# A change to a kernel

A Trainium2 kernel in raw Bass. Each change is traced through the code before it is run; then its result is given, and at the end why.

## The inputs

From the reference program:

~~~python
kernel_name = 'mk_adaln_d1_jaxref_r8_3aa023'
~~~

The reference program's inputs, by name, type and shape:

~~~text
L0_attn_x: float32 [4, 1024, 256]
L0_attn_Wk: float32 [256, 256]
L0_attn_bk: float32 [256]
L0_attn_Wv: float32 [256, 256]
L0_attn_bv: float32 [256]
L0_attn_Wr: float32 [256, 256]
L0_attn_br: float32 [256]
L0_attn_Wo: float32 [256, 256]
L0_attn_bo: float32 [256]
L0_attn_tmk: float32 [1, 1, 256]
L0_attn_tmv: float32 [1, 1, 256]
L0_attn_tmr: float32 [1, 1, 256]
L0_attn_time_decay: float32 [256]
L0_attn_time_first: float32 [256]
L0_ffn_gate_w: float32 [8, 256]
L0_ffn_Wg: float32 [8, 256, 64]
L0_ffn_Wu: float32 [8, 256, 64]
L0_ffn_Wd: float32 [8, 64, 256]
L0_ffn_sWg: float32 [256, 128]
L0_ffn_sWu: float32 [256, 128]
L0_ffn_sWd: float32 [128, 256]
L0_c: float32 [4, 256]
L0_wmod: float32 [256, 1536]
~~~

## The kernel

This version passes the check below. Parts that the changes do not touch are left out, as marked.

~~~python
from collections import namedtuple
from contextlib import ExitStack
import concourse.bass as bass
from concourse import mybir
ALU = mybir.AluOpType
ACT = mybir.ActivationFunctionType
AX = mybir.AxisListType
F32 = mybir.dt.float32
F32R = mybir.dt.float32r
P = 128
B, T, H = 4, 1024, 256
KH = H // P
CH = 512
TT = CH // P
NC = B * T // CH
E, M = 8, 64
NP = E * M // P
NB = NP + 1
EPS = 1e-5
START = -1e30
K, V, R, O = range(4)
NROWS = 26
EXP_SET = "natural_log_exp_and_others"
SILU_SET = "silu_and_others"
Chunk = namedtuple("Chunk", "n batch half")
def chunk(n):
    return Chunk(n, n // 2, n % 2) if 0 <= n < NC else None
def of_chunk(emit):
# ... lines 29 to 32 left out
def adaln_rwkv_moe(nc, x, Wk, bk, Wv, bv, Wr, br, Wo, bo, tmk, tmv, tmr, time_decay, time_first,
# ... lines 34 to 36 left out
    with ExitStack() as ctx:
        def sb(name, shape, dt=F32):
            return ctx.enter_context(nc.sbuf_tensor(name, shape, dt))
        def sem(name):
            return ctx.enter_context(nc.semaphore(name))
        ident = sb("ident", [P, P])
        sel = sb("sel", [2 * E, NP, P], F32R)
        prio = sb("prio", [P, TT, E])
        small = sb("small", [P, 3, TT])
        rows = sb("rows", [NROWS, P])
        cols = sb("cols", [P, NROWS])
        condT = sb("condT", [P, 2 * B])
        decay = sb("decay", [P, KH])
        fall = sb("fall", [P, KH])
        minus_tf = sb("minus_tf", [P, KH])
        half_br = sb("half_br", [P, KH])
        modc = sb("modc", [P, 4, KH, B])
# ... lines 54 to 57 left out
        WT = sb("WT", [P, 4, KH, H])
# ... lines 59 to 61 left out
        rest = sb("rest", [P, 3 * KH])
        w_up_h = sb("w_up_h", [P, KH, 2, NB * P], F32R)
        w_up_l = sb("w_up_l", [P, KH, 2, NB * P], F32R)
# ... lines 65 to 85 left out
        pool_n = sb("pool_n", [P, 2 * KH * CH])
        pool_g = sb("pool_g", [P, NB * CH])
        act = sb("act", [P, NB, CH])
        wmod_sb = pool_x[:, :].rearrange("p (k q) -> p k q", k=KH)
        x1 = [pool_x[:, h * TT * H:(h + 1) * TT * H].rearrange("p (t h) -> p t h", t=TT) for h in range(2)]
        x1.append(x1_third[:, :, :])
        h2 = pool_x[:, 2 * TT * H:].rearrange("p (k n) -> p k n", k=KH)
        w_nat = pool_n[:, :].rearrange("p (w a h) -> p w a h", w=4, a=KH)
        num = pool_n[:, 0:KH * CH].rearrange("p (k n) -> p k n", k=KH)
        den = pool_n[:, KH * CH:].rearrange("p (k n) -> p k n", k=KH)
        w_up = pool_g[:, :].rearrange("p (k g n) -> p k g n", k=KH, g=2)
        sg = pool_g[:, :].rearrange("p (e n) -> p e n", e=NB)
        sel_f = tmp[0:2 * E, 0, :].rearrange("p (i n) -> p i n", i=NP)
        rec = arg[:, 0, :, :]
        rw = num
        mm = [ctx.enter_context(nc.psum_tensor(f"mm{i}", [P, CH], F32)) for i in range(4)]
        yo = [ctx.enter_context(nc.psum_tensor(f"yo{i}", [P, CH], F32)) for i in range(2)]
        tp = ctx.enter_context(nc.psum_tensor("tp", [P, CH], F32))
        cb = ctx.enter_context(nc.psum_tensor("cb", [P, CH], F32))
        comb_bank = {1: cb, 2: cb, 3: cb, 4: tp}
        UP_BANK = (0, 1, 2, 3, 0, 3, 0, 1, 2, 0)
        PROJECT_BANK = (1, 2, 3, 1, 2, 3)
        MODS = (0, 1, 3, 4, 2, 5)
# ... lines 109 to 119 left out
                self.pool_step = sem(f"{name}_pool_step")
                self.rstd_done = sem(f"{name}_rstd_done")
                self.xn_done = sem(f"{name}_xn_done")
                self.turned = sem(f"{name}_turned")
                self.h_done = sem(f"{name}_h_done")
        norm1, norm2 = Norm("n1"), Norm("n2")
        rows_in, mod_in, mod2_in, sq_in, up_in, dn_in, gw_in = (
            sem(n) for n in ("rows_in", "mod_in", "mod2_in", "sq_in", "up_in", "dn_in", "gw_in"))
        consts_done, ident_done, sel_done = sem("consts_done"), sem("ident_done"), sem("sel_done")
        cols_turned, cols_done, cond_done, fall_done, consts2_done = (
            sem(n) for n in ("cols_turned", "cols_done", "cond_done", "fall_done", "consts2_done"))
        modc_mm, modc_done, gates_step, gates_done = (
            sem(n) for n in ("modc_mm", "modc_done", "gates_step", "gates_done"))
        w_turned, wt_done, gwt_done = sem("w_turned"), sem("wt_done"), sem("gwt_done")
        up_hi_done, up_lo_done = sem("up_hi_done"), sem("up_lo_done")
        x_loaded = [sem(f"x_loaded{h}") for h in range(2)]
# ... lines 136 to 146 left out
        bb_done = sem("bb_done")
        aa_done = sem("aa_done")
        part_done = sem("part_done")
# ... lines 150 to 173 left out
        prod_done = sem("prod_done")
        act_done = sem("act_done")
        down_mm = sem("down_mm")
        yT_done = sem("yT_done")
        down_turned = sem("down_turned")
        x2_done = sem("x2_done")
        col = {n: cols[:, 2 * B + KH * i:2 * B + KH * (i + 1)]
               for i, n in enumerate(("tmk", "tmv", "tmr", "bk", "bv", "br", "td", "tf", "bo"))}
        mix_cols = (col["tmk"], col["tmv"], col["tmr"])
        bias_cols = (col["bk"], col["bv"])
        ROUTE_STEPS = 18
        N_CONSTS2 = 4
        block = ctx.enter_context(nc.Block())
        def wait(eng, s, value):
            if value > 0:
                eng.wait_ge(s, value)
        @block.sync
        def _(sp):
            def load(c):
                wait(sp, x1_done, 2 * (c.n - 1))
                sp.dma_start(x_in[c.half][:, :, :], x_chunks[c.n]).then_inc(x_loaded[c.half], 16)
            def store(c):
                sp.wait_ge(x2_done, 2 * (c.n + 1))
                sp.dma_start(out_chunks[c.n], x1[c.n % 3][:, :, :]).then_inc(stored[c.n % 3], 16)
            load(chunk(0))
            for kc in range(KH):
                sp.dma_start(wmod_sb[:, kc, 0:2 * H], wmod[kc * P:(kc + 1) * P, 0:2 * H]).then_inc(mod_in, 16)
            for kc in range(KH):
                sp.dma_start(wmod_sb[:, kc, 2 * H:], wmod[kc * P:(kc + 1) * P, 2 * H:]).then_inc(mod2_in, 16)
            load(chunk(1))
            sp.dma_start(gw[:, :], gate_w).then_inc(gw_in, 16)
            for kc in range(KH):
                for g, (routed, shared) in enumerate(((Wg, sWg), (Wu, sWu))):
                    sp.dma_start(w_up[:, kc, g, P:].rearrange("p (e m) -> p e m", m=M),
                                 routed[:, kc * P:(kc + 1) * P, :].rearrange("e p m -> p e m")).then_inc(up_in, 16)
                    sp.dma_start(w_up[:, kc, g, 0:P], shared[kc * P:(kc + 1) * P, :]).then_inc(up_in, 16)
            sp.dma_start(w_dn[:, 1:, :], Wd.rearrange("(i e) m h -> (e m) i h", e=2)).then_inc(dn_in, 16)
            sp.dma_start(w_dn[:, 0, :], sWd).then_inc(dn_in, 16)
            load(chunk(2))
            for n in range(NC - 1):
# ... lines 214 to 217 left out
            for k in range(2):
                sp.wait_ge(x2_done, 2 * last.n + k + 1)
                sp.dma_start(out_chunks[last.n][:, 2 * k:2 * k + 2, :], x1[last.n % 3][:, 2 * k:2 * k + 2, :]
                             ).then_inc(stored[last.n % 3], 16)
            for h in range(3):
                sp.wait_ge(stored[h], 16 * len([n for n in range(NC) if n % 3 == h])
                           + (16 if last.n % 3 == h else 0))
        @block.gpsimd
        def _(pool):
            nc.gpsimd.memset(ident[:, :], 0.0).then_inc(consts_done, 1)
            nc.gpsimd.memset(sel_f[:, :, :], 0.0).then_inc(consts_done, 1)
            nc.gpsimd.memset(small[:, 0, :], EPS).then_inc(consts_done, 1)
            nc.gpsimd.memset(small[:, 1, :], -0.5).then_inc(consts_done, 1)
            nc.gpsimd.memset(small[:, 2, :], 0.0).then_inc(consts_done, 1)
            pool.wait_ge(consts_done, 5)
            nc.gpsimd.affine_select(out=ident[:, :], in_=ident[:, :], compare_op=ALU.not_equal, fill=1.0,
                                    base=0, pattern=[[-1, P]], channel_multiplier=1).then_inc(ident_done, 1)
            for part in range(2):
                wait(pool, sel_done, part)
                nc.gpsimd.affine_select(
                    out=sel_f[:, :, :].rearrange("p i (e m) -> p i e m", m=M),
# ... lines 239 to 241 left out
            def rstd(norm, c):
                wait(pool, norm.mv_done, TT * (c.n + 1))
                wait(pool, norm.xn_done, TT * c.n)
                nc.gpsimd.tensor_tensor(norm.ve[:, :], norm.mv[:, :, 1], small[:, 0, :], ALU.add
                                        ).then_inc(norm.pool_step, 1)
                pool.wait_ge(norm.pool_step, 3 * c.n + 1)
                nc.gpsimd.tensor_tensor(norm.rstd[:, :], norm.ve[:, :], small[:, 1, :], ALU.pow
                                        ).then_inc(norm.pool_step, 1)
                pool.wait_ge(norm.pool_step, 3 * c.n + 2)
                nc.gpsimd.tensor_tensor(norm.mr[:, :], norm.mv[:, :, 0], norm.rstd[:, :], ALU.mult
                                        ).then_inc(norm.pool_step, 1)
                pool.wait_ge(norm.pool_step, 3 * c.n + 3)
                nc.gpsimd.tensor_tensor(norm.shift[:, :], small[:, 2, :], norm.mr[:, :], ALU.subtract
                                        ).then_inc(norm.rstd_done, 1)
            rstd(norm1, chunk(0))
            rstd(norm1, chunk(1))
            for kc in range(KH):
                for gu in range(2):
                    pool.wait_ge(up_hi_done, 2 * kc + gu + 1)
                    nc.gpsimd.tensor_tensor(w_up_l[:, kc, gu, :], w_up[:, kc, gu, :],
                                            w_up_h[:, kc, gu, :].bitcast(F32), ALU.subtract
                                            ).then_inc(up_lo_done, 1)
            for n in range(NC):
                rstd(norm2, chunk(n))
                if chunk(n + 2):
                    rstd(norm1, chunk(n + 2))
        @block.scalar
        def _(ac):
            def normalise(norm, src, c):
                ac.wait_ge(norm.rstd_done, c.n + 1)
                wait(ac, norm.turned, KH * c.n)
# ... lines 273 to 276 left out
            @of_chunk
            def normalise1(c):
                normalise(norm1, x_in[c.half], c)
            @of_chunk
            def normalise2(c):
                normalise(norm2, x1[c.n % 3], c)
            def mod_of(n, kc, c):
                return modc[:, n, kc, c.batch:c.batch + 1]
            @of_chunk
            def affine1(c, kc):
                src = (tp, cb)[kc] if c.n == 0 else tp
                ac.wait_ge(norm1.turned, KH * c.n + kc + 1)
                wait(ac, mixed_done, 3 * KH * c.n)
                if c.n == 0:
                    ac.wait_ge(modc_done, 2)
                scale, shift = mod_of(1, kc, c), mod_of(0, kc, c)
                last = nc.scalar.activation(hT[c.half][:, kc, 1:CH + 1], src[:, :], ACT.Identity,
                                            bias=shift, scale=scale)
                if c.half == 0:
                    last = nc.scalar.activation(hT[1][:, kc, 0:1], src[:, CH - 1:CH], ACT.Identity,
                                                bias=shift, scale=scale)
                last.then_inc(norm1.h_done, 1)
            @of_chunk
            def affine2(c, kc):
# ... lines 301 to 308 left out
            @of_chunk
            def add_bias(c, j):
                w, kc = divmod(j, KH)
                ac.wait_ge(kvr_mm, 3 * KH * c.n + j + 1)
                nc.scalar.activation(kv[:, w, kc, :], mm[PROJECT_BANK[j]][:, :], ACT.Identity,
                                     bias=bias_cols[w][:, kc:kc + 1]).then_inc(kv_done, 1)
            @of_chunk
            def part_mix(c, w):
                if w == 0:
                    wait(ac, kvr_mm, 3 * KH * c.n)
                for kc in range(KH):
                    if w == 0:
                        ac.wait_ge(norm1.h_done, KH * c.n + kc + 1)
                    nc.scalar.activation(mixed[:, w, kc, :], hT[c.half][:, kc, 0:CH], ACT.Identity,
                                         scale=rest[:, KH * w + kc:KH * w + kc + 1]).then_inc(part_mixed, 1)
            def fall_of(c, j, h, sign, bias):
                ac.wait_ge(gain_done, KH * c.n + h + 1)
# ... lines 326 to 328 left out
            def state_falls(c, h):
                fall_of(c, 1, h, -1.0, decay)
                fall_of(c, 0, h, 1.0, fall)
            @of_chunk
            def state_exponentials(c, h):
                for n, j in enumerate((1, 0)):
                    ac.wait_ge(relu_done, 4 * KH * c.n + 2 * h + n + 1)
                    nc.scalar.activation(arg[:, j, h, :], arg[:, j, h, :], ACT.Exp, scale=-1.0
                                         ).then_inc(exp_done, 1)
# ... lines 338 to 343 left out
            def output_exponential(c, j):
                ac.wait_ge(relu_done, 4 * KH * c.n + KH * (j + 1))
                nc.scalar.activation(arg[:, j, :, :], arg[:, j, :, :], ACT.Exp, scale=-1.0).then_inc(exp_done, 1)
            @of_chunk
            def reciprocal_seed(c):
                ac.wait_ge(den_done, c.n + 1)
                nc.scalar.activation(rec, den, ACT.Ln).then_inc(ln_done, 1)
                ac.wait_ge(ln_done, c.n + 1)
                nc.scalar.activation(rec, rec, ACT.Exp, scale=-1.0).then_inc(rec_done, 1)
            @of_chunk
            def tanh_r(c):
                for kc in range(KH):
                    ac.wait_ge(kvr_mm, 3 * KH * c.n + 2 * KH + kc + 1)
                    nc.scalar.activation(sgm[:, kc, :], mm[PROJECT_BANK[4 + kc]][:, :], ACT.Tanh, scale=0.5,
                                         bias=half_br[:, kc:kc + 1]).then_inc(sgm_done, 1)
            @of_chunk
            def silu(c, e):
                ac.wait_ge(up_mm, 2 * (NB * c.n + e) + 1)
                nc.scalar.activation(sg[:, e, :], mm[UP_BANK[2 * e]][:, :], ACT.Silu).then_inc(silu_done, 1)
            @of_chunk
            def attn_out(c, oc):
                ac.wait_ge(attn_mm, KH * c.n + oc + 1)
                if c.n == 0:
                    ac.wait_ge(gates_done, 1)
                nc.scalar.activation(oT[:, oc, :], yo[oc][:, :], ACT.Identity,
                                     scale=gates[:, 0, oc, c.batch:c.batch + 1],
                                     bias=gate_bo[:, oc, c.batch:c.batch + 1]).then_inc(oT_done, 1)
# ... lines 371 to 376 left out
            def logits_out(c):
                ac.wait_ge(lgT_mm, c.n + 1)
                nc.scalar.activation(lgT[:, :], cb[0:2 * E, :], ACT.Identity).then_inc(lgT_done, 1)
            @of_chunk
            def gap_out(c):
                ac.wait_ge(gap_done, c.n + 1)
                nc.scalar.activation(r1[:, 3, :], r1[:, 2, :], ACT.Tanh, scale=0.5).then_inc(gap_tanh, 1)
            @of_chunk
            def comb_out(c):
                ac.wait_ge(comb_turned, c.n + 1)
                nc.scalar.activation(combT[:, :], cb[0:2 * E, :], ACT.Identity).then_inc(combT_done, 1)
            def split_up():
                ac.wait_ge(up_in, 8 * 16)
                for kc in range(KH):
                    for gu in range(2):
                        nc.scalar.activation(w_up_h[:, kc, gu, :], w_up[:, kc, gu, :], ACT.Identity
                                             ).then_inc(up_hi_done, 1)
            def step(n):
                before, prev, cur, nxt = (chunk(n + d) for d in (-2, -1, 0, 1))
                normalise1(nxt)
                affine2(prev, 0)
                affine2(prev, 1)
                reciprocal_seed(cur)
                affine1(nxt, 0)
                nc.scalar.preload_act_table_set(SILU_SET)
                tanh_r(cur)
                affine1(nxt, 1)
                if n == 0:
                    split_up()
                silu(prev, 0)
                logits_out(prev)
                part_mix(nxt, 0)
                down_out(before, 0)
                silu(prev, 1)
                part_mix(nxt, 1)
# ... lines 412 to 427 left out
                state_exponentials(nxt, 1)
                add_bias(nxt, 3)
                output_falls(nxt)
                normalise2(cur)
                output_exponential(nxt, 2)
                output_exponential(nxt, 3)
            for r0, src in ((0, cond), (8, tmk), (10, tmv), (12, tmr), (14, bk), (16, bv), (18, br),
                            (20, time_decay), (22, time_first)):
                n = src.shape[0]
                ac.dma_start(rows[r0:r0 + n, :], src).then_inc(rows_in, 16)
            ac.dma_start(rows[24:26, :], bo.rearrange("(a h) -> a h", h=P)).then_inc(rows_in, 16)
            for w, src in enumerate((Wk, Wv, Wr, Wo)):
                ac.dma_start(w_nat[:, w, :, :], src.rearrange("(a p) h -> p a h", p=P)).then_inc(sq_in, 16)
            nc.scalar.preload_act_table_set(SILU_SET)
            ac.wait_ge(cols_done, 1)
            nc.scalar.activation(condT[:, :], cols[:, 0:2 * B], ACT.Silu).then_inc(cond_done, 1)
            nc.scalar.preload_act_table_set(EXP_SET)
            nc.scalar.activation(fall[:, :], col["td"], ACT.Exp).then_inc(fall_done, 1)
            ac.wait_ge(consts2_done, N_CONSTS2)
            for kc in range(KH):
                affine1(chunk(0), kc)
            for w in range(3):
                part_mix(chunk(0), w)
# ... lines 451 to 459 left out
            output_exponential(chunk(0), 2)
            output_exponential(chunk(0), 3)
            ac.wait_ge(w_turned, 5)
            for dst in (gw_hl[:, :, 0:E], gwT[:, :, :]):
                nc.scalar.activation(dst, cb[:, 0:KH * E].rearrange("p (k e) -> p k e", k=KH),
                                     ACT.Identity).then_inc(gwt_done, 1)
            for n in range(NC + 2):
                step(n)
        @block.tensor
        def _(pe):
            def turn(norm, c, kc, dst):
                for t in range(TT):
                    last = nc.tensor.transpose(dst[:, t * P:(t + 1) * P], norm.xn[:, t, kc * P:(kc + 1) * P],
                                               ident[:, :])
                last.then_inc(norm.turned, 1)
            @of_chunk
            def turn1(c, kc):
                if kc == 0:
                    pe.wait_ge(norm1.xn_done, TT * (c.n + 1))
                    if c.n >= 2:
                        pe.wait_ge(norm2.h_done, KH * (c.n - 2) + 1)
                else:
                    pe.wait_ge(norm1.h_done, KH * c.n + 1)
                turn(norm1, c, kc, tp)
            @of_chunk
            def turn2(c):
                pe.wait_ge(norm2.xn_done, TT * (c.n + 1))
                if c.n:
                    pe.wait_ge(act_done, NP * c.n)
                else:
                    pe.wait_ge(norm1.h_done, KH * 2)
                turn(norm2, c, 0, tp)
                turn(norm2, c, 1, cb)
            @of_chunk
            def project(c, parts):
                for j in parts:
                    w, oc = divmod(j, KH)
                    if oc == 0:
                        pe.wait_ge(mixed_done, 3 * KH * c.n + KH * (w + 1))
                        if c.n == 0:
                            pe.wait_ge(wt_done, w + 1)
                    if j == 5:
                        pe.wait_ge(kv_done, 4 * c.n + 3)
                    elif c.n >= 2:
                        pe.wait_ge(*((prod_done, NB * (c.n - 2) + 1), (silu_done, NB * (c.n - 2) + 2),
                                     (prod_done, NB * (c.n - 2) + 3), (prod_done, NB * (c.n - 2) + 4),
                                     (silu_done, NB * (c.n - 2) + 5))[j])
                    elif j >= 3:
                        pe.wait_ge(kv_done, 4 * c.n + j - 2)
                    elif c.n == 1:
                        pe.wait_ge(*((kv_done, 4), (sgm_done, 1), (sgm_done, 2))[j])
                    for kc in range(KH):
                        last = nc.tensor.matmul(mm[PROJECT_BANK[j]][:, :], WT[:, w, kc, oc * P:(oc + 1) * P],
                                                mixed[:, w, kc, :], start=(kc == 0), stop=(kc == KH - 1))
                    last.then_inc(kvr_mm, 1)
            @of_chunk
            def attn(c):
                pe.wait_ge(rw_done, c.n + 1)
                if c.n == 0:
                    pe.wait_ge(wt_done, 4)
                    pe.wait_ge(gwt_done, 2)
                    pe.wait_ge(gates_done, 1)
                elif c.n == 1:
                    pe.wait_ge(x1_done, 2)
                else:
                    pe.wait_ge(yT_done, KH * (c.n - 1))
                for oc in range(KH):
                    for kc in range(KH):
                        last = nc.tensor.matmul(yo[oc][:, :], WT[:, O, kc, oc * P:(oc + 1) * P], rw[:, kc, :],
                                                start=(kc == 0), stop=(kc == KH - 1))
                    last.then_inc(attn_mm, 1)
# ... lines 531 to 617 left out
            def down(c, oc):
                if oc == 0:
                    pe.wait_ge(act_done, NP * (c.n + 1))
                    pe.wait_ge(prod_done, NB * (c.n + 1))
                    if c.n == 0:
                        pe.wait_ge(dn_in, 32)
                if c.n == NC - 1:
                    pe.wait_ge(x2_done, 2 * c.n - 1 + oc)
# ... lines 626 to 637 left out
            def step(n):
# ... lines 639 to 642 left out
                turn1(nxt, 1)
                logits(prev)
                up(prev, 2)
                up(prev, 3)
                turn_logits(prev)
                up(prev, 4)
                attn(cur)
                project(nxt, (0, 1))
                up(prev, 5)
                turn_down(before)
                up(prev, 6)
                turn_comb(prev)
                up(prev, 7)
                spread_comb(prev, 1)
# ... lines 657 to 668 left out
            def modulation(parts):
                for n, q in parts:
                    for oc in range(KH):
                        for kc in range(KH):
                            at = (n * KH + oc) * B
                            last = nc.tensor.matmul(
                                yo[0][:, at:at + B], wmod_sb[:, kc, q * H + oc * P:q * H + (oc + 1) * P],
                                condT[:, :].rearrange("p (b k) -> p k b", k=KH)[:, kc, :],
                                start=(kc == 0), stop=(kc == KH - 1))
                last.then_inc(modc_mm, 1)
            def turn_square(w, dst):
                for kc in range(KH):
                    for oc in range(KH):
                        last = nc.tensor.transpose(dst[:, kc * H + oc * P:kc * H + (oc + 1) * P],
                                                   w_nat[:, w, oc, kc * P:(kc + 1) * P], ident[:, :])
                last.then_inc(w_turned, 1)
            pe.wait_ge(ident_done, 1)
            pe.wait_ge(rows_in, 10 * 16)
            nc.tensor.transpose(mm[0][:, 0:NROWS], rows[:, :], ident[0:NROWS, 0:NROWS]).then_inc(cols_turned, 1)
            pe.wait_ge(cond_done, 1)
            pe.wait_ge(mod_in, 2 * 16)
            mods = list(enumerate(MODS))
            modulation(mods[:2])
            pe.wait_ge(norm1.xn_done, TT)
            turn(norm1, chunk(0), 0, tp)
            turn(norm1, chunk(0), 1, cb)
            pe.wait_ge(sq_in, 4 * 16)
            turn_square(K, mm[2])
            turn_square(V, mm[3])
            turn_square(R, yo[1])
            project(chunk(0), range(6))
            pe.wait_ge(mod2_in, 2 * 16)
            modulation(mods[2:])
            turn_square(O, yo[1])
            pe.wait_ge(gw_in, 16)
            for kc in range(KH):
                last = nc.tensor.transpose(cb[:, kc * E:(kc + 1) * E],
# ... lines 706 to 710 left out
        def _(ve):
            def stats(norm, src, c, ready):
                wait(ve, norm.rstd_done, c.n)
                wait(ve, ready[0], ready[1])
                for t in range(TT):
                    nc.vector.bn_stats(norm.stats[:, t, :], src[:, t, :]).then_inc(norm.bn_done, 1)
                ve.wait_ge(norm.bn_done, TT * (c.n + 1))
                nc.vector.memset(pace[:, :], 0.0)
                for t in range(TT):
                    nc.vector.bn_aggr(norm.mv[:, t, :], norm.stats[:, t, :]).then_inc(norm.mv_done, 1)
            @of_chunk
            def stats1(c):
                stats(norm1, x_in[c.half], c, (x_loaded[c.half], 16 * (c.batch + 1)))
            @of_chunk
            def mix(c, w):
                for kc in range(KH):
                    ve.wait_ge(part_mixed, 3 * KH * c.n + KH * w + kc + 1)
                    nc.vector.scalar_tensor_tensor(
                        out=mixed[:, w, kc, :], in0=hT[c.half][:, kc, 1:CH + 1],
                        scalar=mix_cols[w][:, kc:kc + 1], in1=mixed[:, w, kc, :],
                        op0=ALU.mult, op1=ALU.add).then_inc(mixed_done, 1)
            @of_chunk
            def scan_max(c, h):
                if h == 0:
                    if c.half:
                        nc.vector.tensor_copy(state[:, :, :, 0:1], state[:, :, :, CH:CH + 1]).then_inc(seed_done, 1)
                    else:
                        nc.vector.memset(state[:, 0, :, 0:1], START)
                        nc.vector.memset(state[:, 1:3, :, 0:1], 0.0).then_inc(seed_done, 1)
                    ve.wait_ge(seed_done, c.n + 1)
                ve.wait_ge(kv_done, 4 * c.n + h + 1)
                nc.vector.tensor_tensor_scan(state[:, 0, h, 1:CH + 1],
                                             decay[:, h:h + 1].to_broadcast([P, CH]),
                                             kv[:, K, h, :], state[:, 0, h, 0:1], ALU.add, ALU.max
                                             ).then_inc(pp_done, 1)
                ve.wait_ge(pp_done, KH * c.n + h + 1)
                nc.vector.tensor_tensor(tmp[:, h, :], kv[:, K, h, :], state[:, 0, h, 0:CH],
                                        ALU.subtract).then_inc(gain_done, 1)
# ... lines 749 to 751 left out
            def scan_sums(c, h):
                ve.wait_ge(kv_done, 4 * c.n + KH + h + 1)
                ve.wait_ge(exp_done, 6 * c.n + 2 * h + 1)
                nc.vector.tensor_tensor(ev[:, h, :], arg[:, 1, h, :], kv[:, V, h, :], ALU.mult
                                        ).then_inc(ev_done, 1)
                ve.wait_ge(exp_done, 6 * c.n + 2 * h + 2)
                nc.vector.tensor_tensor_scan(state[:, 2, h, 1:CH + 1], arg[:, 0, h, :], arg[:, 1, h, :],
                                             state[:, 2, h, 0:1], ALU.mult, ALU.add).then_inc(bb_done, 1)
                ve.wait_ge(ev_done, KH * c.n + h + 1)
                nc.vector.tensor_tensor_scan(state[:, 1, h, 1:CH + 1], arg[:, 0, h, :], ev[:, h, :],
                                             state[:, 1, h, 0:1], ALU.mult, ALU.add).then_inc(aa_done, 1)
            @of_chunk
            def out_sums(c, n):
                if n == 0:
                    ve.wait_ge(exp_done, 6 * c.n + 5)
                    ve.wait_ge(bb_done, KH * (c.n + 1))
                    nc.vector.tensor_tensor(den, e1_out, bb_prev, ALU.mult).then_inc(part_done, 1)
                elif n == 1:
                    ve.wait_ge(exp_done, 6 * c.n + 6)
                    ve.wait_ge(part_done, 3 * c.n + 1)
                    nc.vector.tensor_tensor(den, den, e2_out, ALU.add).then_inc(den_done, 1)
                elif n == 2:
                    ve.wait_ge(aa_done, KH * (c.n + 1))
                    wait(ve, attn_mm, KH * c.n)
                    nc.vector.tensor_tensor(num, e1_out, aa_prev, ALU.mult).then_inc(part_done, 1)
                elif n == 3:
                    nc.vector.tensor_tensor(ev[:, :, :], e2_out, v_all, ALU.mult).then_inc(part_done, 1)
                else:
                    ve.wait_ge(part_done, 3 * c.n + 3)
                    nc.vector.tensor_tensor(num, num, ev[:, :, :], ALU.add).then_inc(num_done, 1)
            @of_chunk
            def divide(c, n):
                if n == 0:
                    ve.wait_ge(rec_done, c.n + 1)
                    nc.vector.tensor_tensor(tmp[:, :, :], den, rec, ALU.mult).then_inc(newton_done, 1)
                elif n == 1:
                    ve.wait_ge(num_done, c.n + 1)
                    nc.vector.tensor_tensor(ev[:, :, :], num, rec, ALU.mult).then_inc(newton_done, 1)
                elif n == 2:
                    ve.wait_ge(newton_done, 3 * c.n + 2)
                    nc.vector.scalar_tensor_tensor(out=num, in0=tmp[:, :, :], scalar=2.0, in1=ev[:, :, :],
                                                   op0=ALU.subtract, op1=ALU.mult).then_inc(newton_done, 1)
                else:
                    ve.wait_ge(newton_done, 3 * c.n + 3)
                    ve.wait_ge(sgm_done, KH * (c.n + 1))
                    nc.vector.scalar_tensor_tensor(out=rw, in0=sgm[:, :, :], scalar=1.0, in1=num,
                                                   op0=ALU.add, op1=ALU.mult).then_inc(rw_done, 1)
            @of_chunk
            def residual1(c, k):
                if k == 0:
                    wait(ve, stored[c.n % 3], 16 * (c.n // 3))
                ve.wait_ge(attn_turned, 2 * c.n + k + 1)
                nc.vector.tensor_tensor(
                    x1[c.n % 3][:, 2 * k:2 * k + 2, :], yo[k][:, :].rearrange("p (t h) -> p t h", t=2),
                    x_in[c.half][:, 2 * k:2 * k + 2, :], ALU.add).then_inc(x1_done, 1)
# ... lines 807 to 818 left out
            def route(c, first, end):
# ... lines 820 to 822 left out
                V = nc.vector
# ... lines 824 to 882 left out
            def weigh(c, e):
                ve.wait_ge(comb_mm, NP * c.n + e)
                ve.wait_ge(prod_done, NB * c.n + e + 1)
                nc.vector.tensor_tensor(act[:, e, :], comb_bank[e][:, :], sg[:, e, :], ALU.mult).then_inc(act_done, 1)
            @of_chunk
            def stats2(c):
                stats(norm2, x1[c.n % 3], c, (x1_done, 2 * (c.n + 1)))
            def step(n):
                before, prev, cur, nxt, after = (chunk(n + d) for d in (-2, -1, 0, 1, 2))
                divide(cur, 0)
                divide(cur, 1)
                divide(cur, 2)
                divide(cur, 3)
                mix(nxt, 0)
# ... lines 897 to 924 left out
                out_sums(nxt, 4)
            for e in range(E):
                nc.vector.memset(prio[:, :, e], float(E - e))
            nc.vector.memset(hT[0][:, :, 0:1], 0.0)
            ve.wait_ge(sel_done, 2)
            nc.vector.tensor_copy(sel[:, :, :], sel_f[:, :, :])
            ve.wait_ge(cols_turned, 1)
            nc.vector.tensor_copy(cols[:, :], mm[0][:, 0:NROWS]).then_inc(cols_done, 1)
            stats1(chunk(0))
            ve.wait_ge(cols_done, 1)
            nc.vector.tensor_scalar(rest[:, :], cols[:, 2 * B:2 * B + 3 * KH], -1.0, 1.0, ALU.mult, ALU.add
                                    ).then_inc(consts2_done, 1)
            nc.vector.tensor_scalar(minus_tf[:, :], col["tf"], -1.0, None, ALU.mult).then_inc(consts2_done, 1)
            nc.vector.tensor_scalar(half_br[:, :], col["br"], 0.5, None, ALU.mult).then_inc(consts2_done, 1)
            ve.wait_ge(norm1.rstd_done, 1)
            for t in range(TT):
                nc.vector.tensor_scalar(norm1.xn[:, t, :], x_in[0][:, t, :], norm1.rstd[:, t:t + 1],
                                        norm1.shift[:, t:t + 1], ALU.mult, ALU.add).then_inc(norm1.xn_done, 1)
            ve.wait_ge(fall_done, 1)
            nc.vector.tensor_scalar(decay[:, :], fall[:, :], -1.0, None, ALU.mult).then_inc(consts2_done, 1)
            def modulation(n):
                nc.vector.tensor_scalar(modc[:, n, :, :],
                                        yo[0][:, n * KH * B:(n + 1) * KH * B].rearrange("p (k b) -> p k b", b=B),
                                        float(n % 2), None, ALU.add).then_inc(modc_done, 1)
            def square(w, src):
                ve.wait_ge(w_turned, w + 1)
                nc.vector.tensor_scalar(WT[:, w, :, :], src[:, :].rearrange("p (k h) -> p k h", k=KH),
                                        -0.5 if w == O else 1.0, None, ALU.mult).then_inc(wt_done, 1)
            ve.wait_ge(modc_mm, 1)
            modulation(0)
            modulation(1)
            square(K, mm[2])
            square(V, mm[3])
            mix(chunk(0), 0)
            square(R, yo[1])
            mix(chunk(0), 1)
            mix(chunk(0), 2)
            ve.wait_ge(consts2_done, N_CONSTS2)
            scan_max(chunk(0), 0)
            scan_max(chunk(0), 1)
            stats1(chunk(1))
            scan_sums(chunk(0), 0)
            ve.wait_ge(modc_mm, 2)
            modulation(2)
            modulation(3)
            raw = yo[0][:, 4 * KH * B:6 * KH * B].rearrange("p (g k b) -> p g k b", g=2, b=B)
            nc.vector.tensor_scalar(gate_sign[:, :, :, :], raw, 0.0, 2.0, ALU.is_ge, ALU.mult).then_inc(gates_step, 1)
            ve.wait_ge(gates_step, 1)
            nc.vector.tensor_scalar(gate_sign[:, :, :, :], gate_sign[:, :, :, :], -1.0, None, ALU.add
                                    ).then_inc(gates_step, 1)
            ve.wait_ge(gates_step, 2)
            nc.vector.tensor_tensor(gates[:, :, :, :], raw, gate_sign[:, :, :, :], ALU.mult).then_inc(gates_step, 1)
            scan_sums(chunk(0), 1)
            ve.wait_ge(gates_step, 3)
            nc.vector.scalar_tensor_tensor(out=gates[:, :, :, :], in0=gates[:, :, :, :], scalar=0.25,
                                           in1=gate_sign[:, :, :, :], op0=ALU.max, op1=ALU.mult
                                           ).then_inc(gates_step, 1)
            square(O, yo[1])
            out_sums(chunk(0), 0)
            ve.wait_ge(gates_step, 4)
            nc.vector.tensor_tensor(gate_bo[:, :, :], gates[:, 0, :, :],
                                    col["bo"].unsqueeze(2).to_broadcast([P, KH, B]), ALU.mult
                                    ).then_inc(gates_done, 1)
            for n in range(1, 5):
                out_sums(chunk(0), n)
            ve.wait_ge(gwt_done, 2)
            nc.vector.tensor_tensor(gw_hl[:, :, E:2 * E], gwT[:, :, :], gw_hl[:, :, 0:E].bitcast(F32),
                                    ALU.subtract).then_inc(gwt_done, 1)
            for n in range(NC + 2):
                step(n)
_INS = ['L0_attn_x', 'L0_attn_Wk', 'L0_attn_bk', 'L0_attn_Wv', 'L0_attn_bv', 'L0_attn_Wr', 'L0_attn_br',
        'L0_attn_Wo', 'L0_attn_bo', 'L0_attn_tmk', 'L0_attn_tmv', 'L0_attn_tmr', 'L0_attn_time_decay',
        'L0_attn_time_first', 'L0_ffn_gate_w', 'L0_ffn_Wg', 'L0_ffn_Wu', 'L0_ffn_Wd', 'L0_ffn_sWg',
        'L0_ffn_sWu', 'L0_ffn_sWd', 'L0_c', 'L0_wmod']
_ROWS = {'L0_attn_bk', 'L0_attn_bv', 'L0_attn_br', 'L0_attn_tmk', 'L0_attn_tmv', 'L0_attn_tmr',
         'L0_attn_time_decay', 'L0_attn_time_first', 'L0_c'}
def kernel(**inputs):
# ... lines 1002 to 1007 left out
    for name in _INS:
# ... lines 1009 to 1012 left out
        args.append(nc.dram_tensor(f"in_{name}_dram", a.shape, _mybir.dt.from_np(a.dtype), kind="ExternalInput").ap())
    out = nc.dram_tensor("out_0_dram", (B, T, H), F32, kind="ExternalOutput").ap()
# ... lines 1015 to 1018 left out
~~~

## The check

Each version is built for the chip and then run in the instruction-level simulator with its race detector on. The run must end, and the outputs must be finite and agree with the reference within bounds. A version can fail by a data race, a semaphore race, a deadlock, NaN or inf, wrong values, a read of memory that it has not written, or a refusal by the build. The simulator fills memory that was never written with NaN and refuses most reads of bytes that still belong to an earlier tile. The race detector takes semaphore waits and drains, with what follows from them, as order. Queue order serves between TensorE's matmuls and transposes, except in the row-tile case below; on another engine it does not order a compute instruction's write after an earlier compute instruction's read, whatever the distance. It also counts as data races, when nothing orders them, two engines on one PSUM bank and 32-partition quadrant, reads included; two matmuls from different row tiles of one tiling mode into one bank and quadrant; and two Pool instructions in which different Q7 cores both read or both write the same 16 partitions, the cores being counted from each operand's start partition. A wait on an engine's compute instruction covers its earlier compute instructions. Most reads of SBUF or PSUM bytes last written under another tensor's name are refused, padding included.

## Change 1, to the kernel above

~~~diff
--- before.py
+++ after.py
@@ -19,7 +19,7 @@
 EPS = 1e-5
 START = -1e30
 K, V, R, O = range(4)
-NROWS = 26
+NROWS = 18
 EXP_SET = "natural_log_exp_and_others"
 SILU_SET = "silu_and_others"
 Chunk = namedtuple("Chunk", "n batch half")
@@ -44,6 +44,7 @@
         prio = sb("prio", [P, TT, E])
         small = sb("small", [P, 3, TT])
         rows = sb("rows", [NROWS, P])
+        cond_rows = sb("cond_rows", [2 * B, P])
         cols = sb("cols", [P, NROWS])
         condT = sb("condT", [P, 2 * B])
         decay = sb("decay", [P, KH])
@@ -123,9 +124,11 @@
                 self.turned = sem(f"{name}_turned")
                 self.h_done = sem(f"{name}_h_done")
         norm1, norm2 = Norm("n1"), Norm("n2")
-        rows_in, mod_in, mod2_in, sq_in, up_in, dn_in, gw_in = (
-            sem(n) for n in ("rows_in", "mod_in", "mod2_in", "sq_in", "up_in", "dn_in", "gw_in"))
+        cond_in, rows_in, mod_in, mod2_in, up_in, dn_in, gw_in = (
+            sem(n) for n in ("cond_in", "rows_in", "mod_in", "mod2_in", "up_in", "dn_in", "gw_in"))
         consts_done, ident_done, sel_done = sem("consts_done"), sem("ident_done"), sem("sel_done")
+        sq_in = [sem(f"sq_in{w}") for w in range(4)]
+        cond_turned = sem("cond_turned")
         cols_turned, cols_done, cond_done, fall_done, consts2_done = (
             sem(n) for n in ("cols_turned", "cols_done", "cond_done", "fall_done", "consts2_done"))
         modc_mm, modc_done, gates_step, gates_done = (
@@ -177,7 +180,7 @@
         yT_done = sem("yT_done")
         down_turned = sem("down_turned")
         x2_done = sem("x2_done")
-        col = {n: cols[:, 2 * B + KH * i:2 * B + KH * (i + 1)]
+        col = {n: cols[:, KH * i:KH * (i + 1)]
                for i, n in enumerate(("tmk", "tmv", "tmr", "bk", "bv", "br", "td", "tf", "bo"))}
         mix_cols = (col["tmk"], col["tmv"], col["tmr"])
         bias_cols = (col["bk"], col["bv"])
@@ -198,8 +201,14 @@
             load(chunk(0))
             for kc in range(KH):
                 sp.dma_start(wmod_sb[:, kc, 0:2 * H], wmod[kc * P:(kc + 1) * P, 0:2 * H]).then_inc(mod_in, 16)
+            for w, src in enumerate((Wk, Wv, Wr)):
+                sp.dma_start(w_nat[:, w, :, :], src.rearrange("(a p) h -> p a h", p=P)).then_inc(sq_in[w], 16)
+            for r0, src in ((6, bk), (8, bv), (10, br), (14, time_first)):
+                sp.dma_start(rows[r0:r0 + KH, :], src).then_inc(rows_in, 16)
+            sp.dma_start(rows[16:18, :], bo.rearrange("(a h) -> a h", h=P)).then_inc(rows_in, 16)
             for kc in range(KH):
                 sp.dma_start(wmod_sb[:, kc, 2 * H:], wmod[kc * P:(kc + 1) * P, 2 * H:]).then_inc(mod2_in, 16)
+            sp.dma_start(w_nat[:, O, :, :], Wo.rearrange("(a p) h -> p a h", p=P)).then_inc(sq_in[O], 16)
             load(chunk(1))
             sp.dma_start(gw[:, :], gate_w).then_inc(gw_in, 16)
             for kc in range(KH):
@@ -255,12 +264,6 @@
                                         ).then_inc(norm.rstd_done, 1)
             rstd(norm1, chunk(0))
             rstd(norm1, chunk(1))
-            for kc in range(KH):
-                for gu in range(2):
-                    pool.wait_ge(up_hi_done, 2 * kc + gu + 1)
-                    nc.gpsimd.tensor_tensor(w_up_l[:, kc, gu, :], w_up[:, kc, gu, :],
-                                            w_up_h[:, kc, gu, :].bitcast(F32), ALU.subtract
-                                            ).then_inc(up_lo_done, 1)
             for n in range(NC):
                 rstd(norm2, chunk(n))
                 if chunk(n + 2):
@@ -284,7 +287,7 @@
                 return modc[:, n, kc, c.batch:c.batch + 1]
             @of_chunk
             def affine1(c, kc):
-                src = (tp, cb)[kc] if c.n == 0 else tp
+                src = (tp, cb)[kc] if c.n < 2 else tp
                 ac.wait_ge(norm1.turned, KH * c.n + kc + 1)
                 wait(ac, mixed_done, 3 * KH * c.n)
                 if c.n == 0:
@@ -385,12 +388,39 @@
             def comb_out(c):
                 ac.wait_ge(comb_turned, c.n + 1)
                 nc.scalar.activation(combT[:, :], cb[0:2 * E, :], ACT.Identity).then_inc(combT_done, 1)
-            def split_up():
+            def split_up(kc):
                 ac.wait_ge(up_in, 8 * 16)
-                for kc in range(KH):
-                    for gu in range(2):
-                        nc.scalar.activation(w_up_h[:, kc, gu, :], w_up[:, kc, gu, :], ACT.Identity
-                                             ).then_inc(up_hi_done, 1)
+                for gu in range(2):
+                    nc.scalar.activation(w_up_h[:, kc, gu, :], w_up[:, kc, gu, :], ACT.Identity
+                                         ).then_inc(up_hi_done, 1)
+            def first_step():
+                cur, nxt = chunk(0), chunk(1)
+                normalise1(nxt)
+                reciprocal_seed(cur)
+                affine1(nxt, 0)
+                affine1(nxt, 1)
+                part_mix(nxt, 0)
+                nc.scalar.preload_act_table_set(SILU_SET)
+                tanh_r(cur)
+                part_mix(nxt, 1)
+                part_mix(nxt, 2)
+                add_bias(nxt, 0)
+                split_up(0)
+                add_bias(nxt, 1)
+                split_up(1)
+                attn_out(cur, 0)
+                attn_out(cur, 1)
+                state_falls(nxt, 0)
+                nc.scalar.preload_act_table_set(EXP_SET)
+                state_exponentials(nxt, 0)
+                add_bias(nxt, 2)
+                state_falls(nxt, 1)
+                state_exponentials(nxt, 1)
+                add_bias(nxt, 3)
+                output_falls(nxt)
+                normalise2(cur)
+                output_exponential(nxt, 2)
+                output_exponential(nxt, 3)
             def step(n):
                 before, prev, cur, nxt = (chunk(n + d) for d in (-2, -1, 0, 1))
                 normalise1(nxt)
@@ -401,8 +431,6 @@
                 nc.scalar.preload_act_table_set(SILU_SET)
                 tanh_r(cur)
                 affine1(nxt, 1)
-                if n == 0:
-                    split_up()
                 silu(prev, 0)
                 logits_out(prev)
                 part_mix(nxt, 0)
@@ -431,17 +459,14 @@
                 normalise2(cur)
                 output_exponential(nxt, 2)
                 output_exponential(nxt, 3)
-            for r0, src in ((0, cond), (8, tmk), (10, tmv), (12, tmr), (14, bk), (16, bv), (18, br),
-                            (20, time_decay), (22, time_first)):
-                n = src.shape[0]
-                ac.dma_start(rows[r0:r0 + n, :], src).then_inc(rows_in, 16)
-            ac.dma_start(rows[24:26, :], bo.rearrange("(a h) -> a h", h=P)).then_inc(rows_in, 16)
-            for w, src in enumerate((Wk, Wv, Wr, Wo)):
-                ac.dma_start(w_nat[:, w, :, :], src.rearrange("(a p) h -> p a h", p=P)).then_inc(sq_in, 16)
+            ac.dma_start(cond_rows[:, :], cond).then_inc(cond_in, 16)
+            for r0, src in ((0, tmk), (2, tmv), (4, tmr), (12, time_decay)):
+                ac.dma_start(rows[r0:r0 + KH, :], src).then_inc(rows_in, 16)
             nc.scalar.preload_act_table_set(SILU_SET)
+            ac.wait_ge(cond_turned, 1)
+            nc.scalar.activation(condT[:, :], mm[0][:, 0:2 * B], ACT.Silu).then_inc(cond_done, 1)
+            nc.scalar.preload_act_table_set(EXP_SET)
             ac.wait_ge(cols_done, 1)
-            nc.scalar.activation(condT[:, :], cols[:, 0:2 * B], ACT.Silu).then_inc(cond_done, 1)
-            nc.scalar.preload_act_table_set(EXP_SET)
             nc.scalar.activation(fall[:, :], col["td"], ACT.Exp).then_inc(fall_done, 1)
             ac.wait_ge(consts2_done, N_CONSTS2)
             for kc in range(KH):
@@ -463,7 +488,8 @@
             for dst in (gw_hl[:, :, 0:E], gwT[:, :, :]):
                 nc.scalar.activation(dst, cb[:, 0:KH * E].rearrange("p (k e) -> p k e", k=KH),
                                      ACT.Identity).then_inc(gwt_done, 1)
-            for n in range(NC + 2):
+            first_step()
+            for n in range(1, NC + 2):
                 step(n)
         @block.tensor
         def _(pe):
@@ -478,9 +504,11 @@
                     pe.wait_ge(norm1.xn_done, TT * (c.n + 1))
                     if c.n >= 2:
                         pe.wait_ge(norm2.h_done, KH * (c.n - 2) + 1)
+                elif c.n == 1:
+                    pe.wait_ge(gwt_done, 2)
                 else:
                     pe.wait_ge(norm1.h_done, KH * c.n + 1)
-                turn(norm1, c, kc, tp)
+                turn(norm1, c, kc, cb if kc == 1 and c.n == 1 else tp)
             @of_chunk
             def turn2(c):
                 pe.wait_ge(norm2.xn_done, TT * (c.n + 1))
@@ -646,8 +674,12 @@
                 up(prev, 3)
                 turn_logits(prev)
                 up(prev, 4)
-                attn(cur)
-                project(nxt, (0, 1))
+                if n == 0:
+                    project(nxt, (0, 1))
+                    attn(cur)
+                else:
+                    attn(cur)
+                    project(nxt, (0, 1))
                 up(prev, 5)
                 turn_down(before)
                 up(prev, 6)
@@ -677,23 +709,25 @@
                                 start=(kc == 0), stop=(kc == KH - 1))
                 last.then_inc(modc_mm, 1)
             def turn_square(w, dst):
+                pe.wait_ge(sq_in[w], 16)
                 for kc in range(KH):
                     for oc in range(KH):
                         last = nc.tensor.transpose(dst[:, kc * H + oc * P:kc * H + (oc + 1) * P],
                                                    w_nat[:, w, oc, kc * P:(kc + 1) * P], ident[:, :])
                 last.then_inc(w_turned, 1)
             pe.wait_ge(ident_done, 1)
-            pe.wait_ge(rows_in, 10 * 16)
-            nc.tensor.transpose(mm[0][:, 0:NROWS], rows[:, :], ident[0:NROWS, 0:NROWS]).then_inc(cols_turned, 1)
+            pe.wait_ge(cond_in, 16)
+            nc.tensor.transpose(mm[0][:, 0:2 * B], cond_rows[:, :], ident[0:2 * B, 0:2 * B]).then_inc(cond_turned, 1)
             pe.wait_ge(cond_done, 1)
             pe.wait_ge(mod_in, 2 * 16)
             mods = list(enumerate(MODS))
             modulation(mods[:2])
+            pe.wait_ge(rows_in, 9 * 16)
+            nc.tensor.transpose(mm[1][:, 0:NROWS], rows[:, :], ident[0:NROWS, 0:NROWS]).then_inc(cols_turned, 1)
+            turn_square(K, mm[2])
             pe.wait_ge(norm1.xn_done, TT)
             turn(norm1, chunk(0), 0, tp)
             turn(norm1, chunk(0), 1, cb)
-            pe.wait_ge(sq_in, 4 * 16)
-            turn_square(K, mm[2])
             turn_square(V, mm[3])
             turn_square(R, yo[1])
             project(chunk(0), range(6))
@@ -887,6 +921,37 @@
             @of_chunk
             def stats2(c):
                 stats(norm2, x1[c.n % 3], c, (x1_done, 2 * (c.n + 1)))
+            def low_up():
+                for kc in range(KH):
+                    for gu in range(2):
+                        ve.wait_ge(up_hi_done, 2 * kc + gu + 1)
+                        nc.vector.tensor_tensor(w_up_l[:, kc, gu, :], w_up[:, kc, gu, :],
+                                                w_up_h[:, kc, gu, :].bitcast(F32), ALU.subtract
+                                                ).then_inc(up_lo_done, 1)
+            def first_step():
+                cur, nxt, after = chunk(0), chunk(1), chunk(2)
+                divide(cur, 0)
+                divide(cur, 1)
+                mix(nxt, 0)
+                divide(cur, 2)
+                divide(cur, 3)
+                mix(nxt, 1)
+                scan_max(nxt, 0)
+                mix(nxt, 2)
+                scan_max(nxt, 1)
+                low_up()
+                residual1(cur, 0)
+                residual1(cur, 1)
+                stats2(cur)
+                stats1(after)
+                scan_sums(nxt, 0)
+                scan_sums(nxt, 1)
+                out_sums(nxt, 0)
+                out_sums(nxt, 1)
+                low_part(cur)
+                out_sums(nxt, 2)
+                out_sums(nxt, 3)
+                out_sums(nxt, 4)
             def step(n):
                 before, prev, cur, nxt, after = (chunk(n + d) for d in (-2, -1, 0, 1, 2))
                 divide(cur, 0)
@@ -928,20 +993,18 @@
             nc.vector.memset(hT[0][:, :, 0:1], 0.0)
             ve.wait_ge(sel_done, 2)
             nc.vector.tensor_copy(sel[:, :, :], sel_f[:, :, :])
-            ve.wait_ge(cols_turned, 1)
-            nc.vector.tensor_copy(cols[:, :], mm[0][:, 0:NROWS]).then_inc(cols_done, 1)
             stats1(chunk(0))
-            ve.wait_ge(cols_done, 1)
-            nc.vector.tensor_scalar(rest[:, :], cols[:, 2 * B:2 * B + 3 * KH], -1.0, 1.0, ALU.mult, ALU.add
-                                    ).then_inc(consts2_done, 1)
-            nc.vector.tensor_scalar(minus_tf[:, :], col["tf"], -1.0, None, ALU.mult).then_inc(consts2_done, 1)
-            nc.vector.tensor_scalar(half_br[:, :], col["br"], 0.5, None, ALU.mult).then_inc(consts2_done, 1)
             ve.wait_ge(norm1.rstd_done, 1)
             for t in range(TT):
                 nc.vector.tensor_scalar(norm1.xn[:, t, :], x_in[0][:, t, :], norm1.rstd[:, t:t + 1],
                                         norm1.shift[:, t:t + 1], ALU.mult, ALU.add).then_inc(norm1.xn_done, 1)
-            ve.wait_ge(fall_done, 1)
-            nc.vector.tensor_scalar(decay[:, :], fall[:, :], -1.0, None, ALU.mult).then_inc(consts2_done, 1)
+            ve.wait_ge(cols_turned, 1)
+            nc.vector.tensor_copy(cols[:, :], mm[1][:, 0:NROWS]).then_inc(cols_done, 1)
+            ve.wait_ge(cols_done, 1)
+            nc.vector.tensor_scalar(rest[:, :], cols[:, 0:3 * KH], -1.0, 1.0, ALU.mult, ALU.add
+                                    ).then_inc(consts2_done, 1)
+            nc.vector.tensor_scalar(minus_tf[:, :], col["tf"], -1.0, None, ALU.mult).then_inc(consts2_done, 1)
+            nc.vector.tensor_scalar(half_br[:, :], col["br"], 0.5, None, ALU.mult).then_inc(consts2_done, 1)
             def modulation(n):
                 nc.vector.tensor_scalar(modc[:, n, :, :],
                                         yo[0][:, n * KH * B:(n + 1) * KH * B].rearrange("p (k b) -> p k b", b=B),
@@ -953,6 +1016,8 @@
             ve.wait_ge(modc_mm, 1)
             modulation(0)
             modulation(1)
+            ve.wait_ge(fall_done, 1)
+            nc.vector.tensor_scalar(decay[:, :], fall[:, :], -1.0, None, ALU.mult).then_inc(consts2_done, 1)
             square(K, mm[2])
             square(V, mm[3])
             mix(chunk(0), 0)
@@ -964,6 +1029,9 @@
             scan_max(chunk(0), 1)
             stats1(chunk(1))
             scan_sums(chunk(0), 0)
+            scan_sums(chunk(0), 1)
+            for n in range(5):
+                out_sums(chunk(0), n)
             ve.wait_ge(modc_mm, 2)
             modulation(2)
             modulation(3)
@@ -974,23 +1042,20 @@
                                     ).then_inc(gates_step, 1)
             ve.wait_ge(gates_step, 2)
             nc.vector.tensor_tensor(gates[:, :, :, :], raw, gate_sign[:, :, :, :], ALU.mult).then_inc(gates_step, 1)
-            scan_sums(chunk(0), 1)
+            square(O, yo[1])
             ve.wait_ge(gates_step, 3)
             nc.vector.scalar_tensor_tensor(out=gates[:, :, :, :], in0=gates[:, :, :, :], scalar=0.25,
                                            in1=gate_sign[:, :, :, :], op0=ALU.max, op1=ALU.mult
                                            ).then_inc(gates_step, 1)
-            square(O, yo[1])
-            out_sums(chunk(0), 0)
             ve.wait_ge(gates_step, 4)
             nc.vector.tensor_tensor(gate_bo[:, :, :], gates[:, 0, :, :],
                                     col["bo"].unsqueeze(2).to_broadcast([P, KH, B]), ALU.mult
                                     ).then_inc(gates_done, 1)
-            for n in range(1, 5):
-                out_sums(chunk(0), n)
             ve.wait_ge(gwt_done, 2)
             nc.vector.tensor_tensor(gw_hl[:, :, E:2 * E], gwT[:, :, :], gw_hl[:, :, 0:E].bitcast(F32),
                                     ALU.subtract).then_inc(gwt_done, 1)
-            for n in range(NC + 2):
+            first_step()
+            for n in range(1, NC + 2):
                 step(n)
 _INS = ['L0_attn_x', 'L0_attn_Wk', 'L0_attn_bk', 'L0_attn_Wv', 'L0_attn_bv', 'L0_attn_Wr', 'L0_attn_br',
         'L0_attn_Wo', 'L0_attn_bo', 'L0_attn_tmk', 'L0_attn_tmv', 'L0_attn_tmr', 'L0_attn_time_decay',
~~~

### Trace

1. Hunks in order.
- `NROWS` 26 to 18; new SBUF `cond_rows` [8, P]; `col` loses its 2*B offset.
- Semaphores: `cond_in`, `cond_turned`, and `sq_in` as a list of four.
- SP queue now loads Wk, Wv, Wr, five row groups, and Wo later; ACT loads cond and four row groups.
- Pool loses the `w_up_l` subtraction; DVE gains it as `low_up`.
- `affine1` and `turn1`: chunk 1, kc=1 goes to `cb`.
- ACT and DVE get `first_step`; `split_up` takes kc.
- ACT: condT is read from `mm[0]`; fall comes after `cols_done`.
- PE: at n=0 `project(nxt, (0, 1))` precedes `attn`; cond transposes to `mm[0]`, cols to `mm[1]`; `turn_square(K)` is earlier.
- DVE prologue: cols copy after xn, decay after modulation, `scan_sums(chunk(0), 1)` and all five `out_sums(chunk(0), n)` before the gates and before `square(O, yo[1])`.

2. Rows. Is every row written and the count right? ACT writes 0, 2, 4, 12; SP writes 6, 8, 10, 14, and 16:18 for bo. That is 9 DMAs, 2 rows each, covering 0 to 17, and PE waits `rows_in, 9 * 16`, the full total. `col` index i maps to 2i: td is i=6, column 12; tf is 14; bo is 16. It matches. `rest` reads columns 0:6, which are tmk, tmv, tmr.

3. Banks `mm[0]` and `mm[1]`. PE writes `mm[0]`, ACT reads it after `cond_turned`, PE waits `cond_done`. Can `project(chunk(0))` j=0 overwrite `mm[1]` while DVE copies cols? It waits `mixed_done` 2, from `mix(chunk(0), 0)`, later on DVE than the copy, and a wait covers the engine's earlier instructions. Ordered.

4. Startup cycle? PE: cond, `cond_done`, modulation, rows, cols, K, then `norm1.xn_done`. DVE issues xn before it waits `cols_turned`, needing `x_loaded`, `sel_done` and Pool's rstd. ACT's fall waits `cols_done`, after xn. `decay` waits `fall_done`, and ACT waits `consts2_done` 4 after issuing fall. No cycle appears. `yo[0]`: the second modulation comes after `project(chunk(0))`, whose `mixed_done` waits cover DVE's `modulation(0)` and `modulation(1)`.

5. `cb` for chunk 1. PE waits `gwt_done, 2`: ACT's two reads of the gate transposes in `cb` are complete, and DVE's third increment itself waits for 2. `turn2` for chunk 0 waits `norm1.h_done, KH * 2` = 4, so ACT has read `cb`. Closed.

6. `low_up`. `w_up_l` now comes from DVE, both inputs in SBUF at partition 0, each behind `up_hi_done`. The consumers in left-out PE lines keep whatever wait on `up_lo_done` they had. The four increments are the same number.

7. n=0 order on PE: `project(chunk(1), (0, 1))` needs `kv_done` 4, `mixed_done` 8 and `sgm_done` 1. ACT issues `part_mix(nxt, 0)` and then `tanh_r` before `add_bias(nxt, 0)`; DVE's `mix(nxt, 0)` needs only `part_mixed`. `attn` then needs `rw_done`, from DVE's `divide(cur, 3)`, ahead of anything waiting on attn. No cycle among the printed lines.

8. The moved `out_sums(chunk(0), n)`. What do `num` and `den` occupy? `pool_n` is 2*KH*CH = 2048 floats. `num` is 0:1024 and `den` is 1024:2048. `w_nat` is the same `pool_n` viewed as w=4, a=2, h=256, thus 512 floats per matrix: K 0:512, V 512:1024, R 1024:1536, O 1536:2048. So `den` covers R and O.

9. Who still needs O then? SP: `sp.dma_start(w_nat[:, O, :, :], ...).then_inc(sq_in[O], 16)` writes it, and PE's `turn_square(O, yo[1])` reads it after `pe.wait_ge(sq_in[w], 16)`. On PE the order is: `project(chunk(0), range(6))`, wait `mod2_in` 32, `modulation(mods[2:])`, `turn_square(O, yo[1])`, which takes `w_turned` to 4.

10. What orders DVE's den write after those? Old code: `square(O, yo[1])` with `ve.wait_ge(w_turned, w + 1)` = 4 stood before `out_sums(chunk(0), 0)`. New code: before `out_sums(chunk(0), 0)`, DVE has waited `w_turned` at most 3 (`square(R, ...)`), `modc_mm` 1, `kv_done`, and, inside it, `exp_done` 5 and `bb_done` 2. `modc_mm` 2 and `square(O, ...)` come afterwards.

11. Can `exp_done` 5 carry the order indirectly? It comes from ACT's `output_exponential(chunk(0), 2)`, which waits `relu_done`. On ACT the printed `ac.wait_ge(w_turned, 5)` follows both output exponentials. The chain back reaches `kvr_mm` from `project(chunk(0))`, at most 6, which PE issues before `modulation(mods[2:])` and `turn_square(O)`. Prologue lines 451 to 459 of ACT are left out, and so are lines 749 to 751 of DVE; no printed wait there or in the chain names `w_turned` 4, `sq_in[O]` or `modc_mm` 2.

12. So `nc.vector.tensor_tensor(den, e1_out, bb_prev, ALU.mult)` writes floats 1024:2048 on all partitions with nothing ordering it against the Wo DMA's write to 1536:2048 or PE's transposes reading it. `out_sums` n=1 rewrites den too. A race detector that accepts only semaphores and drains as order flags DVE against PE or DVE against the DMA. Values may also break: if the DMA lands early and PE reads in time, WT is right; otherwise Wo or den is corrupt. The race stands whatever the timing.

13. `num` at 0:1024 holds K and V. `square(V, mm[3])` waited `w_turned` 2 earlier, and R was waited at 3. Those quarters are safe; only O is exposed.

14. Other places, briefly. `scan_max(nxt, 0)` overwrites `tmp` after `divide(cur, 3)` waited for `newton_done` 3, so the read of `tmp` is over. `square(O)` among the gates steps: `attn` waits `wt_done, 4`, fine. `cond_rows` adds 512 bytes per partition; the SBUF total cannot be formed from the printed lines.

15. Weighing. Rows, banks, cycles and the chunk 1 reroute close. The removed protection is the `w_turned` 4 wait ahead of the first write to `den`, which aliases Wo's staging area. It is met on every schedule by a detector that looks for order, ahead of any value comparison. The forecast is a data race on `pool_n` between DVE's `den` write and the Wo load or `turn_square(O)`. What could upset it is an order hidden in the left-out prologue lines.

Verdict before the run: it fails with a data race (chance of passing: 5 in 100).

### Result

The version failed with a data race.

~~~text
RaceCondition: Single-core race (core 0)
WRITE(pool_n) without proper synchronization with prior op READ(pool_n) which is PE instruction #59, but this WRITE is only synchronized with PE instructions through #38.
Prior Instruction I-1206 :  PE Matmult wait:S[sq_in3]>=16 out=[dt.float32@yo1_set:[[512, 128], [1, 128]]] in=[dt.float32@ident_set:[[128, 128], [1, 128]], dt.float32@pool_n_set+1536:[[2048, 128], [1, 128]]] start_tensor_calc=True stop_tensor_calc=True is_transpose=True tile_size=(128, 128) tile_position=(0, 0) 
Current Instruction I-2684 : DVE TensorTensor wait:S[bb_done]>=2 out=[dt.float32@pool_n_set+1024:[[2048, 128], [1, 1024]]] in=[dt.float32@arg_set+2048:[[4096, 128], [1, 1024]], dt.float32@state_set+2052:[[3078, 128], [513, 2], [1, 512]]] op=AluOpType.mult  update:S[part_done]++1
~~~

## Trying a fix

Step 10 holds. PE instruction #59, I-1206, is a `turn_square(O, yo[1])` transpose reading `pool_n` from 1536; I-2684 is `out_sums(chunk(0), 0)` writing 1024 onward, synchronized with PE only through #38. DVE needs `w_turned` at 4 before `den`; a wait there keeps the new order.

~~~diff
--- before.py
+++ after.py
@@ -1031,4 +1031,5 @@
             scan_sums(chunk(0), 0)
             scan_sums(chunk(0), 1)
+            ve.wait_ge(w_turned, 4)
             for n in range(5):
                 out_sums(chunk(0), n)
~~~

The fourth `w_turned` increment follows all transposes of O, and PE's wait on `sq_in[O]` also carries the Wo load into that order. PE reaches it through `project(chunk(0), range(6))`, which needs at most `kv_done` 3, and `mod2_in`, so no printed cycle arises. No count changes. The remaining risk is a second fault behind this one, in `first_step` against the left-out PE and DVE lines; a pass is likely. Chance of passing: 85 in 100.

The patched version passed the check.

The run confirms that the wait orders DVE's `den` writes after PE's reads of O; it was not run on a chip. The patch cures the fault. It gives up the overlap of `out_sums(chunk(0), n)` with the second modulation and O's transposes, also for the `num` writes, which do not touch O. Moving `square(O, yo[1])` ahead of the loop would supply the same wait. No run tested any other hunk alone.

## Why change 1 failed

Accesses through two views of one buffer need an order wherever their element ranges meet and at least one of them writes: here the later writer has to wait for the earlier view's last reader. Before the change that wait sat inside `square(O, yo[1])`, so it protected `den` only by standing ahead of `out_sums(chunk(0), 0)`.

A chip could be harmed too: the Trainium skill's architecture page says the engines run independently, synchronised only through semaphores, so `den` may replace Wo before the transpose, or the Wo load may land on `den`.

The trace in hindsight. The forecast was right, and steps 8 to 10 decided it. Step 11 rested partly on left-out lines of ACT and DVE; the message settles that doubt, since the semaphores had ordered DVE only up to a PE instruction ahead of O's transposes. Step 12 left open whether the transpose or the Wo load would be named; the message names the transpose. Step 13's view that K, V and R are covered fits the waits at 2 and 3; the patched version's pass does not test it, since its wait at 4 follows those transposes too. The space total left open in step 14 is settled by the build having run.

To carry over. When writes are moved ahead of a block that also waits, work out in element ranges what the destination aliases, and check that the last reader of each aliased staging buffer is still waited for before the first write.
